# A change to a kernel

A Trainium2 kernel in raw Bass. Each change is traced through the code before it is run; then its result is given, and at the end why.

## The inputs

The reference program's inputs, by name, type and shape:

~~~text
x: float32 [8, 512, 256]
ctx_1024: float32 [8, 1601, 256]
g_xattn: float32 [2]
g_ffn: float32 [2]
L0_xattn_Wv: float32 [256, 256]
L0_xattn_Wk: float32 [256, 256]
L0_xattn_Wq: float32 [256, 256]
L0_xattn_Wo: float32 [256, 256]
L0_xattn_bo: float32 [256]
L0_ffn_Wr: float32 [256, 4]
L0_ffn_br: float32 [4]
L0_ffn_We1: float32 [4, 256, 1024]
L0_ffn_be1: float32 [4, 1024]
L0_ffn_We2: float32 [4, 1024, 256]
L0_ffn_be2: float32 [4, 256]
L1_xattn_Q_weight: float32 [256, 256]
L1_xattn_K_weight: float32 [256, 256]
L1_xattn_V_weight: float32 [256, 256]
L1_xattn_Q_A: float32 [16, 256]
L1_xattn_Q_B: float32 [256, 16]
L1_xattn_K_A: float32 [16, 256]
L1_xattn_K_B: float32 [256, 16]
L1_xattn_V_A: float32 [16, 256]
L1_xattn_V_B: float32 [256, 16]
L1_xattn_O_weight: float32 [256, 256]
L1_ffn_gamma: float32 [256]
L1_ffn_beta: float32 [256]
L1_ffn_w_q: float32 [2048, 256]
L1_ffn_keys: float32 [8, 64, 2, 128]
L1_ffn_key_in: float32 [4096, 256]
L1_ffn_key_out: float32 [4096, 256]
~~~

## The kernel

This version passes the check below. Parts that the changes do not touch are left out, as marked.

~~~python
from contextlib import ExitStack
import concourse.bass as bass
from concourse import mybir
# ... lines 4 to 9 stand in the diff
P = 128
B, S, D = 8, 512, 256
KEYS = 1601
KC = D // P
QT = S // P
NT = B * QT
KT = -(-KEYS // P)
H, DH = 16, 16
HG = 4
# ... lines 19 to 25 left out
class Own:
    def __init__(self, eng, sem, i=0, per=0):
        self.eng, self.sem, self.base, self.n = eng, sem, i * per, 0
    def then(self, ins):
        self.n += 1
        ins.then_inc(self.sem, 1)
        self.eng.wait_ge(self.sem, self.base + self.n)
def gate(eng, sem):
    eng.sem_inc(sem, 1)
class Stage:
    def __init__(self, nc, name):
        self.nc, self.name, self.ctx = nc, name, ExitStack()
    def __enter__(self):
        return self
    def __exit__(self, *exc):
        return self.ctx.__exit__(*exc)
    def sb(self, name, shape, dt=F32):
        return self.ctx.enter_context(self.nc.sbuf_tensor(f"{self.name}_{name}", shape, dt))
    def ps(self, name, shape, dt=F32):
        return self.ctx.enter_context(self.nc.psum_tensor(f"{self.name}_{name}", shape, dt))
def norm_tiles(nc, dve, own, x, out, stats, mv, ve, rstd, gates, var_ready, sd_ready, sd, done):
    gate(dve, gates)
    for q in range(QT):
        ins = nc.vector.bn_stats(stats[:, q, :], x(q))
# ... lines 50 to 52 left out
        ins = nc.vector.bn_aggr(mv[:, q, :], stats[:, q, :])
# ... lines 54 to 60 left out
def project(nc, sem, t):
    PB = 2
    chunks = [("k", m, a, n) for m in range(KC) for a, n in KEY_SPANS] + [("q", m, 0, S) for m in range(KC)]
    NCH, RING = len(chunks), 4
    NKC = KC * len(KEY_SPANS)
    with Stage(nc, "pj") as st:
        ctx = st.sb("ctx", [P, PB, KC, KEYS])
        w = {n: st.sb(n, [P, KC, D]) for n in ("wq", "wk", "wv")}
        xn = st.sb("xn", [P, PB, QT, D])
        xnT = st.sb("xnT", [P, PB, KC, S])
# ... lines 71 to 73 left out
        stats, mv = st.sb("stats", [P, QT, 6]), st.sb("mv", [P, QT, 2])
        ve, sd, rstd = st.sb("ve", [P, QT]), st.sb("sd", [P, QT]), st.sb("rstd", [P, QT])
        ps_t, ps_c, ps_v = st.ps("pst", [P, KC, 512]), st.ps("psc", [P, RING, 512]), st.ps("psv", [P, 2, 512])
        weights, ctx_in, ctx_used = sem("pj_weights"), [sem("pj_ctx0"), sem("pj_ctx1")], sem("pj_ctx_used")
        own, normed, var, sdr = sem("pj_dve_own"), sem("pj_normed"), sem("pj_var"), sem("pj_sd")
        turned, xnT_ready = sem("pj_turned"), sem("pj_xnT")
        mm, first, left, second, third = (sem(f"pj_{n}") for n in ("mm", "part1", "rest", "part2", "part3"))
# ... lines 81 to 208 left out
                        norm_tiles(nc, dve, me, lambda q: t["x_tile"](b * QT + q), lambda q: xn[:, s, q, :],
                                   stats, mv, ve, rstd, t["dve_gate"], var, (sdr, b + 1), sd, normed)
# ... lines 211 to 226 left out
def attend_heads(nc, sem, t):
    SLOTS = G
    PRING, SBANKS, MBANKS = 8, 3, 2
    NST = KT * HG
    max_jobs = [(j, q, h) for j in range(HG) for q in range(QT) for h in range(2)]
    HALF = 1024
# ... lines 233 to 235 left out
    with Stage(nc, "at") as st:
# ... lines 237 to 243 left out
        ps_s, ps_m, ps_o = st.ps("pss", [P, SBANKS, 512]), st.ps("psm", [P, MBANKS, HALF]), st.ps("pso", [P, 512])
# ... lines 245 to 249 left out
        own, acc_out, o_ready, o_stored, ones = (sem(f"at_{n}") for n in ("own", "acc_out", "o_ready", "o_stored", "ones"))
        OWN = 6
        with nc.Block() as block:
# ... lines 253 to 276 left out
                def step(b, g, last):
                    if not last or g == 0:
                        load(*((b, 3) if g == 0 else (b + 1, g - 1)))
                    if not last or g + 1 < G:
                        rows_out(*((b, g + 1) if g + 1 < G else (b + 1, 0)))
                    heads_out(b, g)
# ... lines 283 to 310 left out
                    nc.tensor.transpose(ps_m[0:HG * QT, 0, 0:P], nmax[:, :], t["ident"][:, :]).then_inc(m_turned, 1)
# ... lines 312 to 356 left out
            def _(act):
                act.sem_inc(expd, SBANKS)
                with act.Fori(0, B) as b:
                    for g in range(G):
                        for n in range(NST):
                            u, r = b * G + g, key_rows(n // HG)
                            act.wait_ge(pv, u * NST + n + 1)
                            act.wait_ge(s_mm, u * NST + n + 1)
                            nc.scalar.activation(pr[0:r, (NST * g + n) % PRING, :], ps_s[0:r, (NST * g + n) % SBANKS, :],
                                                 ACT.Exp, scale=SCALE).then_inc(expd, 1)
# ... lines 367 to 411 left out
            def _(pool):
                nc.gpsimd.memset(vw[:, :, :, :], 1.0).then_inc(v_ones, 1)
                pool.sem_inc(v_used, 2)
                pool.sem_inc(v_dense_used, 2)
                pool.wait_ge(v_ones, 1)
                def spread(b, g):
# ... lines 418 to 423 left out
                    pool.sem_inc(v_dense_used, 1)
# ... lines 425 to 428 left out
                for g in range(1, G):
                    spread(B - 1, g)
# ... lines 431 to 552 stand in the diff
                        ins = nc.vector.max(top[:, q, :], logit[:, q, :])
                    me.then(ins)
                    gate(dve, t["dve_gate"])
                    for q in range(QT):
# ... lines 557 to 576 stand in the diff
    NW = 12
    with Stage(nc, "aw") as st:
        ctxT, ctx = st.sb("ctxT", [P, KC, KEYS]), st.sb("ctx", [P, KT, D])
        wgt = {n: st.sb(n, [P, KC, D]) for n in ("q", "k", "v", "oT")}
# ... lines 581 to 583 left out
        xn, xnT, gT = st.sb("xn", [P, QT, D]), st.sb("xnT", [P, KC, S]), st.sb("gT", [P, KC, S])
        prob, pT, uT = st.sb("prob", [P, 2, KEYS]), st.sb("pT", [P, KT, S]), st.sb("uT", [P, KC, S])
        peak, shift, den = st.sb("peak", [P, QT]), st.sb("shift", [P, QT]), st.sb("den", [P, QT])
# ... lines 587 to 593 stand in the diff
        wide, wide_out = sem("aw_wide"), sem("aw_wide_out")
        s_mm, peaked, expd, p_turned, p_out = (sem(f"aw_{n}") for n in ("s_mm", "peaked", "exp", "p_turned", "p_out"))
        GR = [(a, min(4, KT - a)) for a in range(0, KT, 4)]
        WIDE = 4
        with nc.Block() as block:
            @block.sync
            def _(sp):
                for n in ("q", "k", "v", "oT"):
                    sp.dma_start(wgt[n][:, :, :], t["l1_" + n + "_in"]).then_inc(w_in, 16)
                for n in "qkv":
                    sp.dma_start(low[n][0][:, :], t["l1_" + n + "a_in"]).then_inc(w_in, 16)
                    sp.dma_start(low[n][1][:, :], t["l1_" + n + "bT_in"]).then_inc(w_in, 16)
                with sp.Fori(0, B) as b:
                    sp.wait_ge(c_used, b + 1)
                    sp.dma_start(ctxT[:, :, :], t["ctxT_in"][b]).then_inc(c_in, 16)
                    sp.dma_start(ctx[:, 0:KT - 1, :], t["ctx_in"][b, 0:(KT - 1) * P].rearrange("(k p) d -> p k d", p=P))\
                        .then_inc(c_in, 16)
                    sp.dma_start(ctx[0:key_rows(KT - 1), KT - 1, :], t["ctx_in"][b, (KT - 1) * P:KEYS]).then_inc(c_in, 16)
            @block.tensor
            def _(pe):
                pe.sem_inc(c_used, 1)
                pe.wait_ge(w_in, 160)
# ... lines 616 to 629 left out
                with pe.Fori(0, B) as b:
# ... lines 631 to 675 left out
                    pe.sem_inc(c_used, 1)
# ... lines 677 to 682 left out
            def _(act):
                act.sem_inc(expd, 1)
                with act.Fori(0, B) as b:
                    act.wait_ge(var, b + 1)
                    nc.scalar.activation(sd[:, :], ve[:, :], ACT.Sqrt).then_inc(sdr, 1)
# ... lines 688 to 695 left out
            def _(dve):
                dve.sem_inc(p_out, 2)
                dve.sem_inc(wide_out, 1)
                dve.wait_ge(w_in, 160)
                for n, name in enumerate("qkv"):
                    dve.wait_ge(mixed, n + 1)
                    nc.vector.tensor_tensor(full[name][:, :, :], ps_w[:, :, 0:D], wgt[name][:, :, :],
                                            ALU.add).then_inc(mixed_out, 1)
# ... lines 704 to 711 stand in the diff
                    nc.vector.tensor_copy(xnT[:, :, :], ps_w[:, :, :]).then_inc(wide_out, 1)
                    dve.wait_ge(wide, b * WIDE + 2)
                    nc.vector.tensor_copy(gT[:, :, :], ps_w[:, :, :]).then_inc(wide_out, 1)
                    def find_peak(q):
# ... lines 716 to 719 left out
                        nc.vector.tensor_scalar(shift[:, q:q + 1], peak[:, q:q + 1], -SCALE, None,
                                                ALU.mult).then_inc(peaked, 1)
# ... lines 722 to 736 left out
                    me.then(nc.vector.tensor_scalar(fac[:, :], fac[:, :], t["gate_x"](1), None, ALU.mult))
                    dve.wait_ge(wide, b * WIDE + 4)
                    for q in range(QT):
                        ins = nc.vector.scalar_tensor_tensor(t["x_tile"](b * QT + q),
# ... lines 741 to 746 stand in the diff
YH = NK // 2
HT = P // 2
# ... lines 749 to 752 left out
def memory_keys(nc, sem, t, mk, scale, offset):
    PH = 2 * MH
    with Stage(nc, "mk") as st:
        wq, keys = st.sb("wq", [P, PH, D]), st.sb("keys", [P, PH, NK])
        gamma, beta = st.sb("gamma", [P, KC]), st.sb("beta", [P, KC])
        xn, xnT = st.sb("xn", [P, 2, QT, D]), st.sb("xnT", [P, 2, KC, S])
        stats, mv = st.sb("stats", [P, QT, 6]), st.sb("mv", [P, QT, 2])
        ve, sd, rstd = st.sb("ve", [P, QT]), st.sb("sd", [P, QT]), st.sb("rstd", [P, QT])
        bstats, bmv = st.sb("bstats", [P, KC, B, 6]), st.sb("bmv", [P, KC, 2])
        ps_t, ps_k = st.ps("pst", [P, 2, KC, S]), st.ps("psk", [P, 2, 512])
        w_in, own, normed, var, sdr = sem("mk_w"), sem("mk_own"), sem("mk_normed"), sem("mk_var"), sem("mk_sd")
        turned, copied, stored = sem("mk_turned"), sem("mk_copied"), [sem("mk_stored0"), sem("mk_stored1")]
        counted = sem("mk_counted")
        k_mm, k_out, x_stored = sem("mk_k_mm"), sem("mk_k_out"), sem("mk_x_stored")
        HALVES = [(m, c) for m in range(KC) for c in range(2)]
        with nc.Block() as block:
            @block.sync
            def _(sp):
                for s in range(2):
                    sp.sem_inc(stored[s], 1)
# ... lines 773 to 786 left out
            def _(pe):
# ... lines 788 to 805 left out
            def _(act):
# ... lines 807 to 825 left out
                        norm_tiles(nc, dve, me, lambda q: t["x_tile"](b * QT + q), lambda q: xn[:, s, q, :],
                                   stats, mv, ve, rstd, t["dve_gate"], var, (sdr, b + 1), sd, normed)
# ... lines 828 to 845 left out
def memory_tiles(nc, sem, t, out, mk, scale, offset):
# ... lines 847 to 851 left out
    with Stage(nc, "mt") as st:
# ... lines 853 to 865 left out
        diff, ew, den, w, wr = (st.sb("diff", [P, MH, TOP]), st.sb("ew", [P, MH, TOP]), st.sb("den", [P, 2, MH]),
                                st.sb("w", [P, MH, TOP]), st.sb("wrest", [P, SEL]))
# ... lines 868 to 874 left out
        w_in, ready, xl_in, xr_in = sem("mt_w"), sem("mt_ready"), [sem("mt_xl0"), sem("mt_xl1")], [sem("mt_xr0"), sem("mt_xr1")]
        xb_ready, sim_mm, sim_out, picked = sem("mt_xb"), sem("mt_sim_mm"), sem("mt_sim_out"), sem("mt_picked")
        diff_ready, weighed, sel_ready = sem("mt_diff"), sem("mt_weighed"), sem("mt_sel")
        turned, turned_out, hot = sem("mt_turned"), sem("mt_turned_out"), sem("mt_hot")
# ... lines 879 to 882 left out
        def steps(eng, first, step):
            first()
            with eng.Fori(0, NT // 2 - 1) as i:
                for off in range(2):
                    step(i, off, 2)
            for off in range(2):
                step(NT // 2 - 1, off, 1 - off)
        with nc.Block() as block:
# ... lines 891 to 899 left out
                def first():
                    load(0, 0)
                    load(0, 1)
                def step(i, off, ahead):
                    n = 2 * i + off
                    sp.wait_ge(final, n + 2)
                    sp.dma_start(t["out_tiles"][n], o[:, off, :]).then_inc(o_stored[off], 16)
                    if ahead == 2:
                        load(i, off + 2)
# ... lines 909 to 993 left out
                def first():
                    for off in range(2):
                        for c in range(2):
                            half_scores(0, off, c)
                    turn_picks(0, 0, 1)
                    pe.wait_ge(w_in, 64)
                    dense_in(0, 0)
                def step(i, off, ahead):
                    for c in range(2):
                        if ahead == 2:
                            half_scores(i, off + 2, c)
                        scatter(i, off, c)
                    if ahead:
                        turn_picks(i, off + 1, min(ahead - 1, 1))
                        dense_in(i, off + 1)
                    dense_out(i, off)
# ... lines 1010 to 1032 left out
                def first():
                    scores_out(0, 0)
                    exps(0, 0)
                    scores_out(0, 1)
                    gelus(0, 0)
                    exps(0, 1)
                def step(i, off, ahead):
                    if ahead == 2:
                        scores_out(i, off + 2)
                    if ahead:
                        gelus(i, off + 1)
                    if ahead == 2:
                        exps(i, off + 2)
                steps(act, first, step)
            @block.vector
            def _(dve):
# ... lines 1049 to 1051 left out
                nc.vector.tensor_copy(identb[:, :], t["ident"][:, :])
# ... lines 1053 to 1124 left out
                def weigh(i, off):
                    n = 2 * i + off
                    dve.wait_ge(g_out, (n + 1) * ND + 2)
                    for tb in range(HT // TB):
                        for h in range(2):
# ... lines 1130 to 1132 left out
                            nc.vector.tensor_tensor(gv, ps_c[:, h, tb % 2, :].rearrange("p (n y) -> p n y", y=YH), gv,
                                                    ALU.mult).then_inc(w_out, 1)
                def finish(i, off):
# ... lines 1136 to 1139 left out
                    nc.vector.scalar_tensor_tensor(o[:, off, :], ps_u[:, 0:D], t["gate_f"](1), xr[:, off, :],
                                                   ALU.mult, ALU.add).then_inc(final, 1)
                def first():
                    select(0, 0)
                    one_hots(0, 0)
                    select(0, 1)
                def step(i, off, ahead):
                    weigh(i, off)
                    if ahead:
                        one_hots(i, off + 1)
                    if ahead == 2:
                        select(i, off + 2)
                    finish(i, off)
                steps(dve, first, step)
def build(nc, ins, out, debug=None):
    with ExitStack() as ctx:
        def sem(name):
            return ctx.enter_context(nc.semaphore(name))
        memory_of = [ctx.enter_context(nc.sbuf_tensor(n, shape, F32)) for n, shape in (
            ("mk_sb", [P, KC, 2 * MH * NK]), ("scale_sb", [P, KC]), ("offset_sb", [P, KC]))]
        x_life = ctx.enter_context(ExitStack())
        ident = ctx.enter_context(nc.sbuf_tensor("ident_sb", [P, P], F32))
# ... lines 1162 to 1167 stand in the diff
            "ident": ident, "release_x": x_life.close, "memory": memory_of,
            "x_dram": nc.dram_tensor("x_dram", (NT, P, D), F32, kind="Internal").ap(),
            "xT_dram": nc.dram_tensor("xT_dram", (NT, P, KC, P), F32, kind="Internal").ap(),
            "out_tiles": out.rearrange("b (q p) d -> (b q) p d", p=P),
            "gate_x": lambda layer: opened[:, layer:layer + 1],
            "gate_f": lambda layer: opened[:, 2 + layer:3 + layer],
            "ctx_in": ins["ctx"],
# ... lines 1175 to 1189 stand in the diff
        t["m_in_in"] = ins["m_in"].rearrange("(k p) y m -> p k y m", p=P)
        t["w1_in"] = ins["w1"].rearrange("e (k p) f -> p e k f", p=P)
        t["w2_in"] = ins["w2"].rearrange("e (c p) d -> p e c d", p=P)
        gates_opened = sem("gates_opened")
        with nc.Block() as block:
            @block.sync
            def _(sp):
                sp.dma_start(ident[:, :], ins["ident"]).then_inc(t["consts"], 16)
                sp.dma_start(gates[:, :], ins["gates"]).then_inc(t["consts"], 16)
            @block.scalar
            def _(act):
                act.wait_ge(t["consts"], 32)
                nc.scalar.activation(opened[:, :], gates[:, :], ACT.Tanh).then_inc(gates_opened, 1)
# ... lines 1203 to 1210 stand in the diff
        written = sem("written")
        with nc.Block() as block:
            @block.sync
# ... lines 1214 to 1219 stand in the diff
    a = {k: np.asarray(v) for k, v in inputs.items()}
    def rows(v):
        return c(np.broadcast_to(v.reshape(1, -1), (P, v.size)))
    r = {
        "x": a["x"],
# ... lines 1225 to 1231 stand in the diff
        "l1_q": a["L1_xattn_Q_weight"], "l1_k": a["L1_xattn_K_weight"], "l1_v": a["L1_xattn_V_weight"],
# ... lines 1233 to 1238 stand in the diff
        "m_wq": c(a["L1_ffn_w_q"].reshape(2 * MH, KD, D).transpose(1, 0, 2)),
        "m_keys": c(a["L1_ffn_keys"].transpose(3, 2, 0, 1).reshape(KD, 2 * MH, NK)),
        "m_gamma": c(a["L1_ffn_gamma"].reshape(KC, P).T), "m_beta": c(a["L1_ffn_beta"].reshape(KC, P).T),
        "m_in": c(a["L1_ffn_key_in"].reshape(NK, 2, YH, D).transpose(3, 2, 1, 0).reshape(D, YH, P)),
# ... lines 1243 to 1256 left out
    ins = {n: nc.dram_tensor(n, a.shape, mybir.dt.from_np(a.dtype), kind="ExternalInput").ap() for n, a in arrays.items()}
# ... lines 1258 to 1261 left out
~~~

## The check

Each version is built for the chip and then run in the instruction-level simulator with its race detector on. The run must end, and the outputs must be finite and agree with the reference within bounds. A version can fail by a data race, a semaphore race, a deadlock, NaN or inf, wrong values, a read of memory that it has not written, or a refusal by the build. The simulator fills memory that was never written with NaN and refuses most reads of bytes that still belong to an earlier tile.

## Change 1, to the kernel above

~~~diff
--- before.py
+++ after.py
@@ -4,6 +4,7 @@
 F32 = mybir.dt.float32
 BF16 = mybir.dt.bfloat16
 U32 = mybir.dt.uint32
+I32 = mybir.dt.int32
 ALU = mybir.AluOpType
 ACT = mybir.ActivationFunctionType
 AX = mybir.AxisListType
@@ -431,122 +432,158 @@
 E = 4
 F = 4 * D
 FC = F // P
-def experts(nc, sem, t):
-    USES = 1 + E
-    with Stage(nc, "ex") as st:
-        oT = st.sb("oT", [P, KC, S])
-        wo, bo = st.sb("wo", [P, KC, D]), st.sb("bo", [P, D])
-        wr, br, iota = st.sb("wr", [P, KC, E]), st.sb("br", [P, E]), st.sb("iota", [P, E])
-        w1, b1 = st.sb("w1", [P, E, KC, F]), st.sb("b1", [P, E * FC])
-        w2, b2 = st.sb("w2", [P, E, FC, D]), st.sb("b2", [P, E, D])
-        xn, xnT = st.sb("xn", [P, QT, D]), st.sb("xnT", [P, KC, S])
-        hid = st.sb("hid", [P, 2, FC, S])
-        part = st.sb("part", [P, QT, D])
-        stats, mv = st.sb("stats", [P, QT, 6]), st.sb("mv", [P, QT, 2])
-        ve, sd, rstd = st.sb("ve", [P, QT]), st.sb("sd", [P, QT]), st.sb("rstd", [P, QT])
-        logit, top, at = st.sb("logit", [P, QT, 8]), st.sb("top", [P, QT, 8]), st.sb("at", [P, QT, 8], U32)
-        atf, share = st.sb("atf", [P, QT]), st.sb("share", [P, QT, E])
-        ps_o, ps_h, ps_t = st.ps("pso", [P, 2, QT, D]), st.ps("psh", [P, 2, 512]), st.ps("pst", [P, KC, 512])
-        w_in, o_in, o_used = sem("ex_w"), sem("ex_o"), sem("ex_o_used")
-        filled, taken, up, relud = sem("ex_filled"), sem("ex_taken"), sem("ex_up"), sem("ex_relu")
-        own, normed, var, sdr = sem("ex_own"), sem("ex_normed"), sem("ex_var"), sem("ex_sd")
-        turned, xnT_ready, routed, logits_taken = sem("ex_turned"), sem("ex_xnT"), sem("ex_routed"), sem("ex_logits")
-        added, padded = sem("ex_added"), sem("ex_padded")
-        NW = 10
+TOK = 256
+TQ = TOK // P
+FULL_BLOCKS = B * S // TOK
+MAX_BLOCKS = FULL_BLOCKS + E - 1
+REGION = B * S + TOK
+def route(nc, sem, t, st):
+    NW = 6
+    NOWN = 9
+    with Stage(nc, "rt") as st_r:
+        sb, ps = st_r.sb, st_r.ps
+        oT = sb("oT", [P, 2, KC, S])
+        wo, bo, one_row = sb("wo", [P, KC, D]), sb("bo", [1, D]), sb("one_row", [1, P])
+        wr, br, iota = sb("wr", [P, KC, E]), sb("br", [P, E]), sb("iota", [P, E])
+        base0, before_f = sb("base0", [P, E]), sb("before_f", [P, P])
+        before, ones = sb("before", [P, P], BF16), sb("ones", [P, P], BF16)
+        xn, xnT = sb("xn", [P, 2, QT, D]), sb("xnT", [P, KC, S])
+        stats, mv = sb("stats", [P, QT, 6]), sb("mv", [P, QT, 2])
+        ve, sd, rstd = sb("ve", [P, QT]), sb("sd", [P, QT]), sb("rstd", [P, QT])
+        logit, top, at = sb("logit", [P, QT, 8]), sb("top", [P, QT, 8]), sb("at", [P, QT, 8], U32)
+        atf, hot = sb("atf", [P, QT]), sb("hot", [P, QT + 1, E], BF16)
+        place, slotf, slot = sb("place", [P, QT, E]), sb("slotf", [P, QT]), sb("slot", [P, 2, QT], U32)
+        base, zeros = sb("base", [P, E]), sb("zeros", [P, TQ, D])
+        rows, back = sb("rows", [P, 2, NT]), sb("back", [P, 2, NT])
+        moved, step_ = sb("moved", [P, E]), sb("step", [P, E])
+        count, blocks, blocks_u = sb("count", [P, E]), sb("blocks", [P, 1 + E]), sb("blocks_u", [P, E], U32)
+        ps_o, ps_t = ps("pso", [P, 2, QT, D]), ps("pst", [P, KC, 512])
+        ps_l, ps_r = ps("psl", [P, 512]), ps("psr", [P, 512])
+        w_in, made, o_in = sem("rt_w"), sem("rt_made"), [sem("rt_o0"), sem("rt_o1")]
+        projected, taken = sem("rt_projected"), sem("rt_taken")
+        own_a, own_b, normed, var, sdr = sem("rt_own_a"), sem("rt_own_b"), sem("rt_normed"), sem("rt_var"), sem("rt_sd")
+        turned, xnT_ready, routed, hot_ready = sem("rt_turned"), sem("rt_xnT"), sem("rt_routed"), sem("rt_hot")
+        ranked, placed, scattered, xn_free = sem("rt_ranked"), sem("rt_placed"), sem("rt_scattered"), sem("rt_xn_free")
+        counted, tailed = sem("rt_counted"), sem("rt_tailed")
+        def steps(eng, first, step):
+            first()
+            with eng.Fori(0, B // 2 - 1) as i:
+                for s in range(2):
+                    step(i * 2 + s, s, True)
+            step(B - 2, 0, True)
+            step(B - 1, 1, False)
         with nc.Block() as block:
             @block.sync
             def _(sp):
-                for dst, name in ((wo, "wo"), (bo, "bo"), (wr, "wr"), (br, "br"), (iota, "iota_e"),
-                                  (w1, "w1"), (b1, "b1"), (w2, "w2"), (b2, "b2")):
+                for dst, name in ((wo, "wo"), (bo, "bo"), (wr, "wr"), (br, "br"), (iota, "iota_e"), (base0, "base0"),
+                                  (before_f, "before")):
                     sp.dma_start(dst.ap(), t[name + "_in"]).then_inc(w_in, 16)
-                with sp.Fori(0, B) as b:
-                    sp.wait_ge(o_used, b + 1)
-                    sp.dma_start(oT[:, :, :], t["o_dram"][b].rearrange("(k p) n -> p k n", p=P)).then_inc(o_in, 16)
+                sp.wait_ge(counted, 1)
+                for n in range(FULL_BLOCKS, MAX_BLOCKS):
+                    sp.dma_start(t["ys_dram"][n].rearrange("(k p) d -> p k d", p=P), zeros[:, :, :]).then_inc(tailed, 16)
+                def heads_in(b, s):
+                    sp.dma_start(oT[:, s, :, :], t["o_dram"][b].rearrange("(k p) n -> p k n", p=P)).then_inc(o_in[s], 16)
+                heads_in(0, 0)
+                heads_in(1, 1)
+                for e in range(E):
+                    sp.dma_start(st["w1"][:, e, :, :], t["w1_in"][:, e]).then_inc(st["w_in"], 16)
+                    sp.dma_start(st["w2"][:, e, :, :], t["w2_in"][:, e]).then_inc(st["w_in"], 16)
+                sp.dma_start(st["b1"][:, :], t["b1_in"]).then_inc(st["w_in"], 16)
+                sp.dma_start(st["b2"][:, :, :], t["b2_in"]).then_inc(st["w_in"], 16)
+                with sp.Fori(1, B // 2) as i:
+                    for s in range(2):
+                        sp.wait_ge(projected, i * 2 + s - 1)
+                        heads_in(i * 2 + s, s)
+                sp.wait_ge(counted, 2)
+                for e in range(E):
+                    n = sp.value_load(st["table"][0:1, 1 + E + e:2 + E + e], min_val=0, max_val=B * S)
+                    sp.dma_start(t["xs_dram"][e, bass.ds(n, TOK)].rearrange("(k p) d -> p k d", p=P),
+                                 zeros[:, :, :]).then_inc(tailed, 16)
+                sp.wait_ge(tailed, 16 * (E + MAX_BLOCKS - FULL_BLOCKS))
             @block.tensor
             def _(pe):
-                pe.sem_inc(o_used, 1)
-                pe.sem_inc(filled, 1)
-                pe.wait_ge(w_in, 16 * (NW - 1))
-                with pe.Fori(0, B) as b:
-                    pe.wait_ge(o_in, b * 16 + 16)
-                    pe.wait_ge(taken, b * USES + 1)
+                pe.wait_ge(w_in, 16 * (NW + 1))
+                pe.wait_ge(made, 3)
+                def project_heads(b, s):
+                    pe.wait_ge(o_in[s], (b - s) * 8 + 16)
+                    pe.wait_ge(taken, b + 1)
                     for q in range(QT):
                         for k in range(KC):
-                            ins = nc.tensor.matmul(ps_o[:, 0, q, :], oT[:, k, q * P:q * P + P], wo[:, k, :],
-                                                   start=k == 0, stop=k == KC - 1)
-                    ins.then_inc(filled, 1)
-                    pe.wait_ge(filled, b * USES + 2)
-                    pe.sem_inc(o_used, 1)
+                            nc.tensor.matmul(ps_o[:, s, q, :], oT[:, s, k, q * P:q * P + P], wo[:, k, :],
+                                             start=k == 0, stop=False)
+                        ins = nc.tensor.matmul(ps_o[:, s, q, :], one_row[:, :], bo[:, :], start=False, stop=True)
+                    ins.then_inc(projected, 1)
+                def step(b, s, ahead):
+                    if ahead:
+                        project_heads(b + 1, 1 - s)
                     pe.wait_ge(normed, (b + 1) * QT)
-                    for q in range(QT):
-                        for k in range(KC):
-                            ins = nc.tensor.transpose(ps_t[:, k, q * P:q * P + P], xn[:, q, k * P:k * P + P],
-                                                      t["ident"][:, :])
-                    ins.then_inc(turned, 1)
                     pe.wait_ge(xnT_ready, b + 1)
                     for q in range(QT):
                         for k in range(KC):
-                            ins = nc.tensor.matmul(ps_t[:, 0, q * E:q * E + E], xnT[:, k, q * P:q * P + P], wr[:, k, :],
+                            ins = nc.tensor.transpose(ps_t[:, k, q * P:q * P + P], xn[:, s, q, k * P:k * P + P],
+                                                      t["ident"][:, :])
+                    ins.then_inc(turned, 1)
+                    pe.wait_ge(xnT_ready, b + 2)
+                    for q in range(QT):
+                        for k in range(KC):
+                            ins = nc.tensor.matmul(ps_l[:, q * E:q * E + E], xnT[:, k, q * P:q * P + P], wr[:, k, :],
                                                    start=k == 0, stop=k == KC - 1)
                     ins.then_inc(routed, 1)
-                    def up_product(e):
-                        for c in range(FC):
-                            n = e * FC + c
-                            pe.wait_ge(relud, b * E * FC + n + 1)
-                            for k in range(KC):
-                                ins = nc.tensor.matmul(ps_h[:, n % 2, :], w1[:, e, k, c * P:c * P + P], xnT[:, k, :],
-                                                       start=k == 0, stop=k == KC - 1)
-                            ins.then_inc(up, 1)
-                    def down_product(e):
-                        pe.wait_ge(relud, b * E * FC + (e + 1) * FC + 2)
-                        if e:
-                            pe.wait_ge(taken, b * USES + e + 1)
-                        for q in range(QT):
-                            for c in range(FC):
-                                ins = nc.tensor.matmul(ps_o[:, (e + 1) % 2, q, :], hid[:, e % 2, c, q * P:q * P + P],
-                                                       w2[:, e, c, :], start=c == 0, stop=c == FC - 1)
-                        ins.then_inc(filled, 1)
-                    up_product(0)
-                    for e in range(E):
-                        if e + 1 < E:
-                            up_product(e + 1)
-                        down_product(e)
+                    pe.wait_ge(hot_ready, b + 2)
+                    pe.wait_ge(placed, b + 1)
+                    nc.tensor.matmul(ps_r[:, 0:(QT + 1) * E], before[:, :], hot[:, :, :].rearrange("p q e -> p (q e)"),
+                                     start=True, stop=False)
+                    for q in range(QT):
+                        ins = nc.tensor.matmul(ps_r[:, (q + 1) * E:(QT + 1) * E].rearrange("p (q e) -> p q e", e=E),
+                                               ones[:, :], hot[:, q:q + 1, :].broadcast_to([P, QT - q, E]),
+                                               start=False, stop=q == QT - 1)
+                    ins.then_inc(ranked, 1)
+                steps(pe, lambda: project_heads(0, 0), step)
             @block.scalar
             def _(act):
-                act.sem_inc(relud, 2)
-                act.wait_ge(w_in, 16 * (NW - 1))
-                with act.Fori(0, B) as b:
+                def root(b):
                     act.wait_ge(var, b + 1)
                     nc.scalar.activation(sd[:, :], ve[:, :], ACT.Sqrt).then_inc(sdr, 1)
-                    for e in range(E):
-                        act.wait_ge(filled, b * USES + (e if e > 1 else 0) + 1)
-                        for c in range(FC):
-                            n = e * FC + c
-                            act.wait_ge(up, b * E * FC + n + 1)
-                            nc.scalar.activation(hid[:, e % 2, c, :], ps_h[:, n % 2, :], ACT.Relu,
-                                                 bias=b1[:, n:n + 1]).then_inc(relud, 1)
+                def step(b, s, ahead):
+                    act.wait_ge(turned, b + 1)
+                    act.wait_ge(routed, b + 1)
+                    nc.scalar.activation(xnT[:, :, :], ps_t[:, :, :], ACT.Copy).then_inc(xnT_ready, 1)
+                    if ahead:
+                        root(b + 1)
+                act.sem_inc(xnT_ready, 1)
+                act.sem_inc(routed, 1)
+                steps(act, lambda: root(0), step)
             @block.vector
             def _(dve):
-                nc.vector.memset(logit[:, :, :], -3.0e38).then_inc(padded, 1)
-                dve.sem_inc(taken, 1)
-                dve.wait_ge(padded, 1)
-                dve.wait_ge(w_in, 16 * (NW - 1))
-                with dve.Fori(0, B) as b:
-                    me = Own(dve, own, b, 13)
+                nc.vector.memset(logit[:, :, :], -3.0e38)
+                nc.vector.memset(back[:, :, :], 0.0)
+                nc.vector.memset(hot[:, :, :], 0.0).then_inc(hot_ready, 1)
+                nc.vector.memset(one_row[:, :], 1.0).then_inc(made, 1)
+                nc.vector.memset(ones[:, :], 1.0).then_inc(made, 1)
+                dve.wait_ge(hot_ready, 1)
+                dve.wait_ge(w_in, 16 * (NW + 1))
+                nc.vector.tensor_copy(base[:, :], base0[:, :])
+                nc.vector.tensor_copy(before[:, :], before_f[:, :]).then_inc(made, 1)
+                dve.wait_ge(made, 3)
+                dve.sem_inc(taken, 2)
+                dve.sem_inc(placed, 1)
+                def residual(b, s):
+                    me = Own(dve, own_a, b, 4)
                     tiles = t["x"][:, bass.ds(b * QT, QT), :]
-                    dve.wait_ge(filled, b * USES + 2)
-                    nc.vector.tensor_tensor(part[:, :, :], ps_o[:, 0, :, :],
-                                            bo[:, :].unsqueeze(1).broadcast_to([P, QT, D]), ALU.add).then_inc(taken, 1)
-                    dve.wait_ge(taken, b * USES + 2)
-                    me.then(nc.vector.scalar_tensor_tensor(tiles, part[:, :, :], t["gate_x"](0), tiles,
+                    dve.wait_ge(projected, b + 1)
+                    me.then(nc.vector.scalar_tensor_tensor(tiles, ps_o[:, s, :, :], t["gate_x"](0), tiles,
                                                            ALU.mult, ALU.add))
-                    norm_tiles(nc, dve, me, lambda q: t["x_tile"](b * QT + q), lambda q: xn[:, q, :],
+                    dve.sem_inc(taken, 1)
+                    dve.wait_ge(xn_free, b + 1)
+                    norm_tiles(nc, dve, me, lambda q: t["x_tile"](b * QT + q), lambda q: xn[:, s, q, :],
                                stats, mv, ve, rstd, t["dve_gate"], var, (sdr, b + 1), sd, normed)
-                    dve.wait_ge(turned, b + 1)
-                    nc.vector.tensor_copy(xnT[:, :, :], ps_t[:, :, :]).then_inc(xnT_ready, 1)
-                    dve.wait_ge(routed, b + 1)
-                    me.then(nc.vector.tensor_tensor(logit[:, :, 0:E],
-                                                    ps_t[:, 0, 0:QT * E].rearrange("p (q e) -> p q e", e=E),
+                    assert me.n == 4, me.n
+                def step(b, s, ahead):
+                    if ahead:
+                        residual(b + 1, 1 - s)
+                    me = Own(dve, own_b, b, NOWN)
+                    dve.wait_ge(routed, b + 2)
+                    me.then(nc.vector.tensor_tensor(logit[:, :, 0:E], ps_l[:, 0:QT * E].rearrange("p (q e) -> p q e", e=E),
                                                     br[:, :].unsqueeze(1).broadcast_to([P, QT, E]), ALU.add))
                     gate(dve, t["dve_gate"])
                     for q in range(QT):
@@ -557,20 +594,155 @@
                         ins = nc.vector.max_index(at[:, q, :], top[:, q, :], logit[:, q, :])
                     me.then(ins)
                     me.then(nc.vector.tensor_copy(atf[:, :], at[:, :, 0]))
+                    nc.vector.tensor_tensor(hot[:, 0:QT, :], iota[:, :].unsqueeze(1).broadcast_to([P, QT, E]),
+                                            atf[:, :].unsqueeze(2).broadcast_to([P, QT, E]), ALU.is_equal).then_inc(hot_ready, 1)
+                    dve.wait_ge(ranked, b + 1)
+                    me.then(nc.vector.tensor_tensor(place[:, :, :], ps_r[:, 0:QT * E].rearrange("p (q e) -> p q e", e=E),
+                                                    base[:, :].unsqueeze(1).broadcast_to([P, QT, E]), ALU.add))
+                    me.then(nc.vector.tensor_tensor(place[:, :, :], place[:, :, :], hot[:, 0:QT, :], ALU.mult))
+                    me.then(nc.vector.tensor_tensor(base[:, :], base[:, :], ps_r[:, QT * E:(QT + 1) * E], ALU.add))
+                    me.then(nc.vector.tensor_reduce(slotf[:, :], place[:, :, :], AX.X, ALU.add))
+                    nc.vector.tensor_copy(slot[:, s, :], slotf[:, :])
+                    me.then(nc.vector.tensor_copy(rows[:, 0, bass.ds(b * QT, QT)], slotf[:, :]))
+                    dve.sem_inc(placed, 1)
+                steps(dve, lambda: residual(0, 0), step)
+                me = Own(dve, own_b, B, NOWN)
+                me.then(nc.vector.tensor_tensor(count[:, :], base[:, :], base0[:, :], ALU.subtract))
+                me.then(nc.vector.tensor_scalar(blocks_u[:, :], count[:, :], float(TOK - 1), None, ALU.add))
+                me.then(nc.vector.tensor_scalar(blocks_u[:, :], blocks_u[:, :], TOK.bit_length() - 1, None,
+                                                ALU.logical_shift_right))
+                me.then(nc.vector.memset(blocks[:, 0:1], 0.0))
+                me.then(nc.vector.tensor_copy(blocks[:, 1:1 + E], blocks_u[:, :]))
+                me.then(nc.vector.tensor_scalar(blocks[:, 1:1 + E], blocks[:, 1:1 + E], 1.0, None, ALU.max))
+                for e in range(1, E):
+                    me.then(nc.vector.tensor_tensor(blocks[:, 1 + e:2 + e], blocks[:, 1 + e:2 + e], blocks[:, e:e + 1], ALU.add))
+                nc.vector.tensor_copy(st["table"][:, 0:1 + E], blocks[:, :])
+                me.then(nc.vector.scalar_tensor_tensor(moved[:, :], blocks[:, 0:E], -float(TOK), base0[:, :], ALU.mult, ALU.add))
+                me.then(nc.vector.tensor_tensor(step_[:, 1:E], moved[:, 1:E], moved[:, 0:E - 1], ALU.subtract))
+                for e in range(1, E):
+                    me.then(nc.vector.tensor_scalar(rows[:, 1, :], rows[:, 0, :], float(e * REGION), step_[:, e:e + 1],
+                                                    ALU.is_ge, ALU.mult))
+                    me.then(nc.vector.tensor_tensor(back[:, e % 2, :], rows[:, 1, :], back[:, 1 - e % 2, :], ALU.add))
+                nc.vector.tensor_tensor(t["slots"][:, :], rows[:, 0, :], back[:, (E - 1) % 2, :], ALU.subtract)
+                nc.vector.tensor_copy(st["table"][:, 1 + E:1 + 2 * E], count[:, :]).then_inc(counted, 1)
+            @block.gpsimd
+            def _(pool):
+                nc.gpsimd.memset(zeros[:, :, :], 0.0).then_inc(counted, 1)
+                pool.sem_inc(xn_free, 2)
+                def step(b, s, ahead):
+                    pool.wait_ge(placed, b + 2)
+                    gate(pool, t["pool_gate"])
                     for q in range(QT):
-                        ins = nc.vector.tensor_scalar(share[:, q, :], iota[:, :], atf[:, q:q + 1], t["gate_f"](0),
-                                                      ALU.is_equal, ALU.mult)
-                    me.then(ins)
-                    for e in range(E):
-                        dve.wait_ge(filled, b * USES + e + 3)
-                        nc.vector.tensor_tensor(part[:, :, :], ps_o[:, (e + 1) % 2, :, :],
-                                                b2[:, e, :].unsqueeze(1).broadcast_to([P, QT, D]), ALU.add).then_inc(taken, 1)
-                        dve.wait_ge(taken, b * USES + e + 3)
-                        for q in range(QT):
-                            ins = nc.vector.scalar_tensor_tensor(t["x_tile"](b * QT + q), part[:, q, :],
-                                                                 share[:, q, e:e + 1], t["x_tile"](b * QT + q),
-                                                                 ALU.mult, ALU.add)
-                        me.then(ins)
+                        nc.gpsimd.indirect_dma_start(
+                            out=t["xs_rows"], out_offset=bass.IndirectOffsetOnAxis(ap=slot[:, s, q:q + 1], axis=0),
+                            in_=xn[:, s, q, :], in_offset=None).then_inc(scattered, 16)
+                    pool.wait_ge(scattered, b * 16 * QT + 16 * QT)
+                    pool.sem_inc(xn_free, 1)
+                steps(pool, lambda: None, step)
+def experts(nc, sem, t):
+    with Stage(nc, "ex") as stage:
+        w1, b1 = stage.sb("w1", [P, E, KC, F]), stage.sb("b1", [P, E * FC])
+        w2, b2 = stage.sb("w2", [P, E, FC, D]), stage.sb("b2", [P, E, D])
+        table = stage.sb("table", [P, 1 + 2 * E], I32)
+        w_in = sem("ex_w")
+        route(nc, sem, t, {"w1": w1, "b1": b1, "w2": w2, "b2": b2, "table": table, "w_in": w_in})
+        xs, xsT = stage.sb("xs", [P, TQ, D]), stage.sb("xsT", [P, KC, TOK])
+        hid, y = stage.sb("hid", [P, FC, TOK]), stage.sb("y", [P, TQ, D])
+        HB = 4
+        ps_h, ps_o, ps_t = stage.ps("psh", [P, HB, 512]), stage.ps("pso", [P, TQ, 512]), stage.ps("pst", [P, KC, TOK])
+        xs_in, turned, xsT_ready = sem("ex_xs"), sem("ex_turned"), sem("ex_xsT")
+        up, relud, down, y_ready, y_stored = sem("ex_up"), sem("ex_relu"), sem("ex_down"), sem("ex_y"), sem("ex_stored")
+        def starts(eng):
+            return [eng.value_load(table[0:1, e:e + 1], min_val=0 if e == 0 else e, max_val=MAX_BLOCKS)
+                    for e in range(E + 1)]
+        def rows_of(dram, e, n, first):
+            row = nc.s_assert_within((n - first) * TOK, 0, REGION - TOK, skip_runtime_bounds_check_because=
+                                     "an expert has at most B * S tokens, so n - first <= B * S / TOK")
+            return dram[e, bass.ds(row, TOK)].rearrange("(k p) d -> p k d", p=P)
+        with nc.Block() as block:
+            @block.sync
+            def _(sp):
+                sp.sem_inc(turned, 1)
+                first = starts(sp)
+                for e in range(E):
+                    with sp.Fori(first[e], first[e + 1]) as n:
+                        sp.wait_ge(turned, n + 1)
+                        sp.dma_start(xs[:, :, :], rows_of(t["xs_dram"], e, n, first[e])).then_inc(xs_in, 16)
+                sp.wait_ge(turned, first[E] + 1)
+                sp.dma_start(xs[:, :, :], t["xs_dram"][0, 0:TOK].rearrange("(k p) d -> p k d", p=P)).then_inc(xs_in, 16)
+            @block.tensor
+            def _(pe):
+                pe.wait_ge(w_in, 16 * (2 * E + 2))
+                first = starts(pe)
+                def turn(n):
+                    pe.wait_ge(xs_in, n * 16 + 16)
+                    pe.wait_ge(xsT_ready, n + 1)
+                    for q in range(TQ):
+                        for k in range(KC):
+                            ins = nc.tensor.transpose(ps_t[:, k, q * P:q * P + P], xs[:, q, k * P:k * P + P],
+                                                      t["ident"][:, :])
+                    ins.then_inc(turned, 1)
+                turn(0)
+                for e in range(E):
+                    with pe.Fori(first[e], first[e + 1]) as n:
+                        def up_product(c):
+                            pe.wait_ge(relud, n * FC + c + 1)
+                            for k in range(KC):
+                                ins = nc.tensor.matmul(ps_h[:, c % HB, 0:TOK], w1[:, e, k, c * P:c * P + P], xsT[:, k, :],
+                                                       start=k == 0, stop=k == KC - 1)
+                            ins.then_inc(up, 1)
+                        def down_product(c):
+                            pe.wait_ge(relud, n * FC + c + 1 + HB)
+                            for q in range(TQ):
+                                ins = nc.tensor.matmul(ps_o[:, q, 0:D], hid[:, c, q * P:q * P + P], w2[:, e, c, :],
+                                                       start=c == 0, stop=c == FC - 1)
+                            ins.then_inc(down, 1)
+                        pe.wait_ge(xsT_ready, n + 2)
+                        for c in range(FC + 2):
+                            if c < FC:
+                                up_product(c)
+                            if c == FC // 2:
+                                turn(n + 1)
+                            if c == 2:
+                                pe.wait_ge(y_ready, n + 1)
+                            if c >= 2:
+                                down_product(c - 2)
+            @block.scalar
+            def _(act):
+                act.sem_inc(relud, HB)
+                act.sem_inc(down, 1)
+                act.wait_ge(w_in, 16 * (2 * E + 2))
+                first = starts(act)
+                for e in range(E):
+                    with act.Fori(first[e], first[e + 1]) as n:
+                        act.wait_ge(down, n * FC + 1)
+                        for c in range(FC):
+                            act.wait_ge(up, n * FC + c + 1)
+                            nc.scalar.activation(hid[:, c, :], ps_h[:, c % HB, 0:TOK], ACT.Relu,
+                                                 bias=b1[:, e * FC + c:e * FC + c + 1]).then_inc(relud, 1)
+                        act.wait_ge(y_ready, n + 2)
+                        act.dma_start(t["ys_dram"][bass.ds(n, 1)].rearrange("a (k p) d -> p (a k) d", p=P),
+                                      y[:, :, :]).then_inc(y_stored, 16)
+                act.wait_ge(y_stored, first[E] * 16 + 1)
+                gate(act, t["act_gate"])
+            @block.vector
+            def _(dve):
+                dve.sem_inc(xsT_ready, 1)
+                dve.sem_inc(y_ready, 1)
+                dve.sem_inc(y_stored, 1)
+                dve.wait_ge(w_in, 16 * (2 * E + 2))
+                first = starts(dve)
+                dve.wait_ge(turned, 2)
+                nc.vector.tensor_copy(xsT[:, :, :], ps_t[:, :, :]).then_inc(xsT_ready, 1)
+                for e in range(E):
+                    with dve.Fori(first[e], first[e + 1]) as n:
+                        dve.wait_ge(turned, n + 3)
+                        dve.wait_ge(up, n * FC + FC)
+                        nc.vector.tensor_copy(xsT[:, :, :], ps_t[:, :, :]).then_inc(xsT_ready, 1)
+                        dve.wait_ge(down, n * FC + FC + 1)
+                        dve.wait_ge(y_stored, n * 16 + 1)
+                        nc.vector.tensor_tensor(y[:, :, :], ps_o[:, :, 0:D],
+                                                b2[:, e, :].unsqueeze(1).broadcast_to([P, TQ, D]), ALU.add).then_inc(y_ready, 1)
 def attend_wide(nc, sem, t):
     R = 16
     SCALE = 1.0 / float(D) ** 0.5
@@ -587,7 +759,9 @@
         fac = st.sb("fac", [P, QT])
         stats, mv = st.sb("stats", [P, QT, 6]), st.sb("mv", [P, QT, 2])
         ve, sd, rstd = st.sb("ve", [P, QT]), st.sb("sd", [P, QT]), st.sb("rstd", [P, QT])
+        y, slot = st.sb("y", [P, QT, D]), st.sb("slot", [P, QT], U32)
         ps_s, ps_p, ps_w = st.ps("pss", [P, 4, 512]), st.ps("psp", [P, 2, 4, P]), st.ps("psw", [P, 2, 512])
+        y_in, y_used, slot_ready = sem("aw_y"), sem("aw_y_used"), sem("aw_slot")
         w_in, c_in, c_used = sem("aw_w"), sem("aw_c"), sem("aw_c_used")
         mixed, mixed_out = sem("aw_mixed"), sem("aw_mixed_out")
         own, normed, var, sdr = sem("aw_own"), sem("aw_normed"), sem("aw_var"), sem("aw_sd")
@@ -704,8 +878,13 @@
                 for n, dst in enumerate((amat, cmat)):
                     dve.wait_ge(mixed, n + 4)
                     nc.vector.tensor_copy(dst[:, :, :], ps_w[:, :, 0:D]).then_inc(mixed_out, 1)
+                dve.sem_inc(y_used, 1)
                 with dve.Fori(0, B) as b:
-                    me = Own(dve, own, b, 3 + QT + 2)
+                    me = Own(dve, own, b, 4 + QT + 2)
+                    dve.wait_ge(y_in, b * 16 * QT + 16 * QT)
+                    tiles = t["x"][:, bass.ds(b * QT, QT), :]
+                    me.then(nc.vector.scalar_tensor_tensor(tiles, y[:, :, :], t["gate_f"](0), tiles, ALU.mult, ALU.add))
+                    dve.sem_inc(y_used, 1)
                     norm_tiles(nc, dve, me, lambda q: t["x_tile"](b * QT + q), lambda q: xn[:, q, :],
                                stats, mv, ve, rstd, t["dve_gate"], var, (sdr, b + 1), sd, normed)
                     dve.wait_ge(wide, b * WIDE + 1)
@@ -741,6 +920,18 @@
                                                              ps_w[:, q // 2, (q % 2) * D:(q % 2) * D + D],
                                                              fac[:, q:q + 1], t["x_tile"](b * QT + q), ALU.mult, ALU.add)
                     ins.then_inc(wide_out, 1)
+            @block.gpsimd
+            def _(pool):
+                with pool.Fori(0, B) as b:
+                    pool.wait_ge(y_used, b + 1)
+                    gate(pool, t["pool_gate"])
+                    nc.gpsimd.tensor_copy(slot[:, :], t["slots"][:, bass.ds(b * QT, QT)]).then_inc(slot_ready, 1)
+                    pool.wait_ge(slot_ready, b + 1)
+                    gate(pool, t["pool_gate"])
+                    for q in range(QT):
+                        nc.gpsimd.indirect_dma_start(
+                            out=y[:, q, :], out_offset=None, in_=t["ys_rows"],
+                            in_offset=bass.IndirectOffsetOnAxis(ap=slot[:, q:q + 1], axis=0)).then_inc(y_in, 16)
 MH, NK, KD = 8, 64, 128
 TOP = 8
 SEL = MH * TOP
@@ -1162,6 +1353,9 @@
         gates = ctx.enter_context(nc.sbuf_tensor("gates_sb", [P, 4], F32))
         opened = ctx.enter_context(nc.sbuf_tensor("opened_sb", [P, 4], F32))
         x = x_life.enter_context(nc.sbuf_tensor("x_rows", [P, NT, D], F32))
+        slots = x_life.enter_context(nc.sbuf_tensor("slots_sb", [P, NT], U32))
+        xs_dram = nc.dram_tensor("xs_dram", (E, REGION, D), F32, kind="Internal").ap()
+        ys_dram = nc.dram_tensor("ys_dram", (MAX_BLOCKS, TOK, D), F32, kind="Internal").ap()
         t = {
             "x": x[:, :, :], "x_in": ins["x"].rearrange("b (q p) d -> p (b q) d", p=P),
             "x_tile": lambda n: x[:, bass.ds(n, 1), :].rearrange("p a d -> p (a d)"),
@@ -1175,15 +1369,17 @@
             "ctxT_in": ins["ctxT"].rearrange("b (k p) n -> b p k n", p=P),
             "x_loaded": sem("x_loaded"), "consts": sem("consts"), "consts_n": 32,
             "dve_gate": sem("dve_gate"), "pool_gate": sem("pool_gate"),
-            "pe_gate": sem("pe_gate"),
+            "pe_gate": sem("pe_gate"), "act_gate": sem("act_gate"),
             "k_dram": nc.dram_tensor("k_dram", (B, 3, D, KEYS), BF16, kind="Internal").ap(),
             "q_dram": nc.dram_tensor("q_dram", (B, 3, D, S), BF16, kind="Internal").ap(),
             "v_dram": nc.dram_tensor("v_dram", (B, G, P, KT * HG * DH), F32, kind="Internal").ap(),
+            "xs_dram": xs_dram, "xs_rows": xs_dram.rearrange("e n d -> (e n) d"), "slots": slots,
+            "ys_dram": ys_dram, "ys_rows": ys_dram.rearrange("e n d -> (e n) d"),
             "o_dram": nc.dram_tensor("o_dram", (B, D, S), F32, kind="Internal").ap(),
         }
         for n in ("wq", "wk", "wv", "wo", "wr", "l1_q", "l1_k", "l1_v", "l1_oT"):
             t[n + "_in"] = ins[n].rearrange("(k p) n -> p k n", p=P)
-        for n in ("bo", "br", "iota_e", "b1", "b2") + tuple(f"l1_{a}{b}" for a in "qkv" for b in ("a", "bT")):
+        for n in ("bo", "br", "iota_e", "base0", "before", "b1", "b2") + tuple(f"l1_{a}{b}" for a in "qkv" for b in ("a", "bT")):
             t[n + "_in"] = ins[n]
         for n in ("m_wq", "m_keys", "m_gamma", "m_beta", "m_iota", "m_out", "m_iota8"):
             t[n + "_in"] = ins[n]
@@ -1203,8 +1399,7 @@
         project(nc, sem, t)
         attend_heads(nc, sem, t)
         experts(nc, sem, t)
-        if debug != 2:
-            attend_wide(nc, sem, t)
+        attend_wide(nc, sem, t)
         if debug is None or debug > 3:
             memory(nc, sem, t, out)
             return
@@ -1214,6 +1409,7 @@
             def _(sp):
                 sp.dma_start(out.rearrange("b (q p) d -> p (b q) d", p=P), x[:, :, :]).then_inc(written, 16)
                 sp.wait_ge(written, 16)
+        t["release_x"]()
 def laid_out(inputs):
     import numpy as np
     c = np.ascontiguousarray
@@ -1225,7 +1421,7 @@
         "ctx": a["ctx_1024"],
         "ctxT": c(a["ctx_1024"].transpose(0, 2, 1)),
         "wq": c(a["L0_xattn_Wq"].T), "wk": c(a["L0_xattn_Wk"].T), "wv": c(a["L0_xattn_Wv"].T),
-        "wo": c(a["L0_xattn_Wo"].T), "bo": rows(a["L0_xattn_bo"]),
+        "wo": c(a["L0_xattn_Wo"].T), "bo": c(a["L0_xattn_bo"].reshape(1, D)),
         "wr": a["L0_ffn_Wr"], "br": rows(a["L0_ffn_br"]),
         "w1": a["L0_ffn_We1"], "b1": c(a["L0_ffn_be1"].reshape(E * FC, P).T),
         "w2": a["L0_ffn_We2"], "b2": rows(a["L0_ffn_be2"]).reshape(P, E, D),
@@ -1233,6 +1429,8 @@
         "l1_oT": c(a["L1_xattn_O_weight"].T),
         "gates": rows(np.concatenate([a["g_xattn"], a["g_ffn"]])),
         "ident": np.eye(P, dtype=np.float32),
+        "base0": c(np.broadcast_to(np.arange(E, dtype=np.float32) * REGION, (P, E))),
+        "before": np.triu(np.ones((P, P), np.float32), 1),
         "iota_e": c(np.broadcast_to(np.arange(E, dtype=np.float32), (P, E))),
     }
     r |= {
~~~

### Trace

1. The hunks in order.
 - Header: adds `I32`.
 - Experts replaced: `route` (stage "rt", new SBUF and PSUM, semaphores `rt_*`) sorts tokens into `xs_dram` by indirect scatter; `experts` loops over 256-row blocks with register bounds read from `table`.
 - `attend_wide`: new `y`, `slot`, `y_in`, `y_used`, `slot_ready`; an added residual, a new pool queue, and `Own` period 4+QT+2.
 - `build`: `slots`, `xs_dram`, `ys_dram`, `act_gate`, extra inputs; `bo` becomes [1,D]; the `debug != 2` condition goes; `release_x` is called on the debug path.
 - `laid_out`: `base0`, `before`, `bo`.

2. Constants: TQ=2, FULL_BLOCKS=16, MAX_BLOCKS=19, REGION=4352, FC=8, QT=4, KC=2. Input loads: seven names against `16 * (NW + 1)` with NW=6, so 112 on both sides. Expert weights: 4+4+1+1=10 DMAs against `16 * (2 * E + 2)`=160. Both agree.

3. PSUM. In `route`: `pso` 4 banks, `pst` 2, `psl` 1, `psr` 1, so 8. In `experts`: `psh` 4, `pso` 2, `pst` 2 KiB is 1, so 7. SBUF: w1 and w2 are 32 KiB each, x 32, mk 8, and the route stage roughly 45, far below 208 KiB.

4. Are projections safe? `taken` starts at 2 and rises after each residual. `project_heads(2,0)` waits for 3, so residual 0 has finished with `ps_o[:, 0]`; `project_heads(1,1)` waits for 2. Slots 0 and 1 cover separate bank pairs. Within a bank the q groups run one after another, so a later `start` clears bits only of a finished group, which by the Trainium skill's PSUM page leaves its data. `o_in[s]` waits (b-s)*8+16: b=0 gives 16, b=2 gives 32, b=7 gives 64. `heads_in(2,0)` waits for projected 1, `heads_in(7,1)` for 6, each being the old reader of that slot.

5. Does the loop PE/ACT/DVE/Pool stall? DVE does residual 0 first, then step 0: residual 1 needs projected 2, which PE issues at the head of its step 0 with `taken` 2 present. Its norm needs `var` answered by `root(1)`, which ACT reaches after `turned` 1 and `routed` 1 (the seed). PE transposes tile 0 on `normed` 4 and `xnT_ready` 1 (seed). Copy gives `xnT_ready` 2, PE routes, `routed` 2, DVE logits. `hot_ready` 2, `placed` 1 (seed), `ranked` 1, `placed` 2, scatter 0, `xn_free` 3. Residual 2 waits for 3. At b=7 there is no look-ahead and nothing waits on more. No cycle.

6. Buffer reuse here. `xnT` is overwritten by copy b after `routed` b+1, the end of reading b-1. `ps_t` is overwritten after `xnT_ready` b+1. `ps_l` of step b+1 follows `hot_ready` b+2, later than the logit read. `ps_r` follows `placed` b+1. `hot` of step b follows the DVE wait on `ranked` b. `slot[:, s]` at b was last read by scatter b-2; residual b+1 already waited for xn_free b+2, meaning scatters up to b-1. At b=7, residual 7 waited for 8, so scatters through 5, which is the slot-1 predecessor.

7. `own_b` count in a step: logit, max, max_index, atf, place, product, base, reduce, rows = 9 = NOWN. `own_a`: 1+3=4; the old total 13 = 1+3+5+4 confirms three in `norm_tiles`. The tail starts at base 72, consistent.

8. Can `counted` be met by the wrong increment? Pool's memset gives one; DVE's comes after all eight tiles, which need `heads_in`, issued after SP's `wait_ge(counted, 1)`. So 1 is always the zeros. Unsynced early memsets (`logit`, `back`) precede the `hot` memset on a strict FIFO engine, and the wait is on the latter. `base` is likewise covered by `made` 3.

9. Ranking. `before` is strictly upper, so column q,e holds earlier partitions; the `ones` products add q to columns q+1 up to QT. The last column of `hot` stays zero from the memset, so column QT is the tile total. The first matmul starts all 20 columns. `stop` is set only on the last product; the skill says `last_mm` has no effect. Counts and ranks are whole: one-hot bf16 is exact, and the sums are fp32.

10. Slot remap. moved[e]=4352e-256*first_e, and the sum of steps up to e is moved[e], so slots = rank+256*first_e. `back` alternates: e=1 writes 1, e=2 writes 0, e=3 writes 1, read at (E-1)%2=1. Blocks: (count+255)>>8 on U32, then max 1, cumulative; the bound is 16+3=19. The two table copies are in order and the later carries `counted`; SP then reads columns 5 to 8, which are counts.

11. Is memory read unwritten? A block of expert e reads to count rounded up to 256. SP zeroes 256 rows from count, so each block is filled, and an empty expert gets one zero block. count 4096 plus 256 equals 4352, in bounds. `ys_dram` blocks 16 to 18 are zeroed first and at least 16 blocks are written. SP's tail zeroing overlaps the final scatters in time; rows below count and rows from count on are disjoint. Rows within scatters are unique by rank. `tailed` 7*16 and `scattered` 64 per tile are full totals, as the DMA page asks.

12. Expert loop. `turn(0)` takes xs_in 16 and xsT_ready 1; turned 2; copy gives 2; body 0 waits for 2. `turn(1)` at c=4 waits xs_in 32, from SP on turned 2. DVE copies on turned 3 and up 8, so all readers of `xsT` are done. The last turn uses SP's extra load, so counts close at first[E]. `relud` for up: seed 4, bank c%4 needs n*8+c+1; for down, n*8+c+5 is that block's own Relu. `hid` is rewritten after down 8n+1. `ps_o` is restarted after y_ready n+1; its two q groups have their own banks. `y` waits y_stored 16n+1, everything issued. ACT issues its store after all Relus, so DVE's wait is never circular.

13. Stage reuse. `xs` and others take route's space after its Block closes; every route DMA into or out of that space has been awaited: `o_in`, `scattered`, `tailed`, `w_in`. The expert weights lie in the outer stage.

14. `attend_wide`. y_in waits 64(b+1); `y` and `slot` are refilled after y_used b+1, which follows the residual and hence the gathers. `slots` was written before the Block ended, and values below 4864 copy exactly. Own becomes 4+QT+2 for one added `then`. The gather result times gate_f(0) matches the removed `share` product, b2 included.

15. Operands. Pool touches no PSUM; each DVE operation takes at most one PSUM input; offsets are [P,1] per DMA. `bo` [1,D] meets `one_row` [1,P] as K=1, both fp32. Builder handling of the register-bounded loops and the integer shift immediate cannot be settled from the code.

16. Weighing: no fault was found. The riskiest access is SP's register-addressed tail zeroing beside the last scatters, closed by `1 + E + e` reading the final count so the rows are disjoint. The residual risk is a builder or detector that treats such addresses more coarsely. The forecast is a pass.

Verdict before the run: it passes the check (chance of passing: 73 in 100).

### Result

The version passed the check.

## Why change 1 passed

A near version failed with a semaphore race:

~~~text
SemaphoreRace: PE (I-7133) waits for semaphore $154 rt_o >= 16, which can be met by SP (I-7027) (incremented it to 16) and also by SP (I-7028) (incremented it to 32): on hardware the wait may pass after either.
~~~

From that version to this one (the hunks that bear on the fault; 10 others are left out):

~~~diff
--- before.py
+++ after.py
@@ -453,8 +455,10 @@
         place, slotf, slot = sb("place", [P, QT, E]), sb("slotf", [P, QT]), sb("slot", [P, 2, QT], U32)
         base, zeros = sb("base", [P, E]), sb("zeros", [P, TQ, D])
+        rows, back = sb("rows", [P, 2, NT]), sb("back", [P, 2, NT])
+        moved, step_ = sb("moved", [P, E]), sb("step", [P, E])
         count, blocks, blocks_u = sb("count", [P, E]), sb("blocks", [P, 1 + E]), sb("blocks_u", [P, E], U32)
         ps_o, ps_t = ps("pso", [P, 2, QT, D]), ps("pst", [P, KC, 512])
         ps_l, ps_r = ps("psl", [P, 512]), ps("psr", [P, 512])
-        w_in, made, o_in = sem("rt_w"), sem("rt_made"), sem("rt_o")
+        w_in, made, o_in = sem("rt_w"), sem("rt_made"), [sem("rt_o0"), sem("rt_o1")]
         projected, taken = sem("rt_projected"), sem("rt_taken")
         own_a, own_b, normed, var, sdr = sem("rt_own_a"), sem("rt_own_b"), sem("rt_normed"), sem("rt_var"), sem("rt_sd")
@@ -475,6 +479,9 @@
                                   (before_f, "before")):
                     sp.dma_start(dst.ap(), t[name + "_in"]).then_inc(w_in, 16)
+                sp.wait_ge(counted, 1)
+                for n in range(FULL_BLOCKS, MAX_BLOCKS):
+                    sp.dma_start(t["ys_dram"][n].rearrange("(k p) d -> p k d", p=P), zeros[:, :, :]).then_inc(tailed, 16)
                 def heads_in(b, s):
-                    sp.dma_start(oT[:, s, :, :], t["o_dram"][b].rearrange("(k p) n -> p k n", p=P)).then_inc(o_in, 16)
+                    sp.dma_start(oT[:, s, :, :], t["o_dram"][b].rearrange("(k p) n -> p k n", p=P)).then_inc(o_in[s], 16)
                 heads_in(0, 0)
                 heads_in(1, 1)
@@ -499,5 +506,5 @@
                 pe.wait_ge(made, 3)
                 def project_heads(b, s):
-                    pe.wait_ge(o_in, b * 16 + 16)
+                    pe.wait_ge(o_in[s], (b - s) * 8 + 16)
                     pe.wait_ge(taken, b + 1)
                     for q in range(QT):
~~~

The place that broke is the pair of head loads that SP issues in `route` before its loop. `heads_in(0, 0)` and `heads_in(1, 1)` are issued with no wait between them, while PE's first projection needs only `oT` slot 0.

In the near version both loads incremented one `rt_o`, and PE waited on `b * 16 + 16`, which is 16 for b=0. The message names that wait, I-7133, and two SP increments that can meet it, I-7027 and I-7028. These are likely the two opening loads. The rule comes from the message and from the Trainium skill's DMA page: a DMA's engines finish separately, so load 1's partial increments can fill the count before load 0 has landed. One semaphore per slot is needed where a wait counts only some of the loads in flight and the others are ordered neither after the wait nor after the increments it counts.

Here `o_in` is `[sem("rt_o0"), sem("rt_o1")]`, the load does `.then_inc(o_in[s], 16)` and PE waits `(b - s) * 8 + 16`: 16, 32, 48, 64 on each slot. Two loads on one slot never overlap: `heads_in(2, 0)` waits for `projected` 1, and that projection had already waited for `o_in[0]` at 16. `heads_in(3, 1)` waits for `projected` 2 in the same way. So each wait has one set of increments that can meet it. A chip was not run.

The trace in hindsight. The forecast was right. Step 4 decided it: it computed the per-slot waits and the `projected` gates correctly, but did not ask whether the other slot's load could meet a wait, which is what the split semaphores prevent. Step 16 put the main risk at the tail zeroing instead.

Step 3 is false in "the route stage roughly 45": `oT` 8, `xn` 8, `xnT` 4, `wo` 2, `zeros` 2, `bo` 1 and the small tiles come to about 28 KiB. The space conclusion stands.

The result settles step 15's doubt: the build accepted the register-bounded loops and the shift immediate. Step 7 inferred `norm_tiles`' three increments, whose lines are partly left out, from the old period of 13.

To carry over. When a change double-buffers DMA loads that are issued back to back, check that each slot has its own completion semaphore, or that the waits count all the loads in flight, and that a later load on the same semaphore is ordered after the wait on the previous one or after the increments which that wait counts.
